# A change to a kernel

A Trainium2 kernel in raw Bass. Each change is traced through the code before it is run; then its result is given, and at the end why.

## The inputs

From the reference program:

~~~python
kernel_name = 'mk_conv_seq_d1_conv_nchw512_2362bf'
_drawn_inputs = setup_inputs
def setup_inputs(seed: int = 0):
    np.random.seed(seed)
    _w = jnp.asarray
    def _rec_inputs():
        import jax
        import jax.numpy as jnp
        _gk = jax.random.key(seed)
        x = 7.22e-05 + 1 * jax.random.normal(jax.random.fold_in(_gk, 1), (16, 512, 32, 32), jnp.float32)
        return x
    x = _rec_inputs()
    def _L0_conv_setup():
        import jax, jax.numpy as jnp
        import numpy as np
        N_HEADS = 8
        N_GROUPS = 32
        EPS = 1e-05
        key = jax.random.key(seed)
        ks = jax.random.split(key, 3)
        B, C, H, W = (16, 512, 32, 32)
        x = jax.random.normal(ks[0], (B, C, H, W), dtype=jnp.float32)
        gn_w = jnp.ones((C,), dtype=jnp.float32)
        gn_b = jnp.zeros((C,), dtype=jnp.float32)
        qkv_w = jax.random.normal(ks[1], (3 * C, C), dtype=jnp.float32) * (1.0 / np.sqrt(C))
        qkv_b = jnp.zeros((3 * C,), dtype=jnp.float32)
        proj_w = jax.random.normal(ks[2], (C, C), dtype=jnp.float32) * (1.0 / np.sqrt(C))
        proj_b = jnp.zeros((C,), dtype=jnp.float32)
        return {'x': x, 'gn_w': gn_w, 'gn_b': gn_b, 'qkv_w': qkv_w, 'qkv_b': qkv_b, 'proj_w': proj_w, 'proj_b': proj_b}
    _L0_conv_all = _L0_conv_setup()
    _L0_conv_in = {k: v for k, v in _L0_conv_all.items() if k in ('gn_w', 'gn_b', 'qkv_w', 'qkv_b', 'proj_w', 'proj_b', )}
    del _L0_conv_all
    return {
        "x": x,
        "L0_conv_gn_w": _L0_conv_in["gn_w"],
        "L0_conv_gn_b": _L0_conv_in["gn_b"],
        "L0_conv_qkv_w": _L0_conv_in["qkv_w"],
        "L0_conv_qkv_b": _L0_conv_in["qkv_b"],
        "L0_conv_proj_w": _L0_conv_in["proj_w"],
        "L0_conv_proj_b": _L0_conv_in["proj_b"],
    }
def setup_inputs(seed=0):
    import zlib
    import numpy as np
    out = dict(_drawn_inputs(seed))
    spreads = {'L0_conv_gn_w': (1.0, 0.6),
     'L0_conv_gn_b': (0.0, 0.1),
     'L0_conv_qkv_b': (0.0, 0.1),
     'L0_conv_proj_b': (0.0, 0.1)}
    factors = {}
    for name, (base, spread) in spreads.items():
        noise = np.random.default_rng([zlib.crc32(name.encode()), seed]).standard_normal(out[name].shape)
        drawn = base * np.exp(spread * noise) if base else spread * noise
        out[name] = jnp.asarray(drawn.astype(out[name].dtype))
    for name, factor in factors.items():
        out[name] = (out[name] * factor).astype(out[name].dtype)
    return out
~~~

## The kernel

This version passes the check below. Parts that the changes do not touch are left out, as marked.

~~~python
from contextlib import ExitStack
import concourse.bass as bass
from concourse import mybir
F32 = mybir.dt.float32
F16 = mybir.dt.float16
U32 = mybir.dt.uint32
ALU = mybir.AluOpType
ACT = mybir.ActivationFunctionType
AX = mybir.AxisListType
RMAX = bass.bass_isa.ReduceOp.max
P = 128
HEADS = 8
GROUPS = 32
EPS = 1e-5
HI, LO = 0, 1
XS = 2.0 ** 7
ROW = 2.0 ** 14
TOP = 2.0 ** 15
PS = 2.0 ** 14
SLOTS = ([("proj", n, m) for n in range(2) for m in range(4)]
         + [("qk", 2, n) for n in range(4)] + [("qk", 3, n) for n in range(4)]
         + [("v", s, 0) for s in range(8)]
         + [("qk", 0, n) for n in range(4)] + [("qk", 1, n) for n in range(4)])
AHEAD = 16
HEAD_START = SLOTS[AHEAD:AHEAD + 12]
FIRST_SLOTS = SLOTS[AHEAD + 12:]
W_ORDER = [8, 9, 10, 11, 4, 5, 6, 7, 0, 1, 2, 3]
STACK = [0, 1, 0, 2]
SUM_STEPS = [2, 3, 4, 6]
MEAN_STEP = 7
SQUARE_STEPS = [8, 10, 11, 12]
VAR_STEP = 15
RSQRT_STEP = 16
NORM_STEPS = [18, 20, 22, 24]
PARTS_STEPS = [20, 22, 24, 28]
def filler_number(b, slot):
    if isinstance(b, int) and b == 0 and slot < 8:
        return 12 + slot
    return b * 32 + 8 + slot
def kernel_body(nc, x, gn_w, gn_b, qkv_w, qkv_b, proj_w, proj_b, out):
    B, C, HH, WW = x.shape
    T = HH * WW
    D = C // HEADS
    KC = C // P
    PAIRS = HEADS // 2
    ST = T // P
    STEPS = HEADS * ST
    TG = 2 * P
    CPG = C // GROUPS
    assert (C, T, D, KC, STEPS, CPG) == (512, 1024, 64, 4, 64, 16) and B % 2 == 0
    assert CPG * T == 2 ** 14
    xr_v = x.rearrange("b c h w -> b c (h w)")
    out_v = out.rearrange("b c h w -> b c (h w)")
    with ExitStack() as ctx:
        def sb(name, shape, dt):
            return ctx.enter_context(nc.sbuf_tensor(name, shape, dt))
        def sem(name):
            return ctx.enter_context(nc.semaphore(name))
        Wqkv = sb("Wqkv", [P, 2, KC, 3 * C], F16)
        Wp = sb("Wp", [P, 2, KC, C], F16)
        XN = sb("XN", [P, 2, 2, KC, T], F16)
        xc = sb("xc", [P, KC, T], F32)
        V = sb("V", [P, 2, 2, ST, C], F16)
        PT = sb("PT", [P, 2, 2, ST, P], F16)
        Pr = sb("Pr", [P, T], F32)
        yf = sb("yf", [P, 512], F32)
        nat = sb("nat", [P, 2, 2, 512], F16)
        QK = sb("QK", [P, 3, 3, 2, T], F16)
        QS, KH, KL = QK[:, 0], QK[:, 1], QK[:, 2]
        AT = sb("AT", [P, 2, KC, T], F16)
        on = sb("on", [P, 4, D], F32)
        at = sb("at", [P, TG], F32)
        xres = sb("xres", [P, 2, 512], F32)
        id32 = sb("id32", [P, P], F32)
        gavg = sb("gavg", [P, P], F32)
        acc = sb("acc", [P, 2, 4], F32)
        rinv = sb("rinv", [P, 2, 4], F32)
        nmax = sb("nmax", [P, 4], F32)
        nbias = sb("nbias", [P, 4], F32)
# ... lines 80 to 90 left out
        bound = sb("bound", [P, 12], F32)
        dots = sb("dots", [P, 12], F32)
        tmp = sb("tmp", [P, 12], F32)
        omega = sb("omega", [P, 12], F32)
        top2 = sb("top2", [P, 2], F32)
        gtop = sb("gtop", [P, 2], F32)
        borrowed = QK[:].rearrange("p a b c d -> p (a b c d)").bitcast(F32)
        wn = borrowed[:, 0:12 * C].rearrange("p (m c) -> p m c", c=C)
        wpn = borrowed[:, 12 * C:16 * C].rearrange("p (m c) -> p m c", c=C)
        borrowed_v = V[:].rearrange("p a b c d -> p (a b c d)").bitcast(F32)
        prod = borrowed_v[:, 0:12 * C].rearrange("p (m c) -> p m c", c=C)
        gw = borrowed_v[:, 12 * C:13 * C]
        gb = borrowed_v[:, 13 * C:14 * C]
        diag = borrowed_v[:, 14 * C:15 * C].rearrange("p (m c) -> p m c", c=P)
        ones = borrowed_v[:, 15 * C:15 * C + P]
        unused = AT[:].rearrange("p a b t -> p (a b t)").rearrange("p (n c) -> p n c", c=512)
        SC = ctx.enter_context(nc.psum_tensor("SC", [P, 2, T], F32))
        TP = ctx.enter_context(nc.psum_tensor("TP", [P, ST, P], F32))
        AV = ctx.enter_context(nc.psum_tensor("AV", [P, 2, TG], F32))
        FB = ctx.enter_context(nc.psum_tensor("FB", [P, 512], F32))
        TPB = TP[:, 0:4, :].rearrange("p c t -> p (c t)")
        wbank = SC[:].rearrange("p a (b m c) -> p (a b) m c", b=2, c=P)
        gn_loaded = sem("gn_loaded")
        w_loaded = [sem(f"w_loaded{c}") for c in range(3)]
        bias_loaded = sem("bias_loaded")
        wp_loaded = sem("wp_loaded")
        consts = sem("consts")
        w_times_gn = sem("w_times_gn")
        w_summed = sem("w_summed")
        omega_ready = sem("omega_ready")
        scaled_act = sem("scaled_act")
        scaled_dve = sem("scaled_dve")
        tops = sem("tops")
        v_bounds = sem("v_bounds")
        v_bounds_wide = sem("v_bounds_wide")
        wp_scaled = sem("wp_scaled")
        w_turned = sem("w_turned")
        w_hi = sem("w_hi")
        w_lo = sem("w_lo")
        xc_loaded = [sem(f"xc_loaded{c}") for c in range(KC)]
        res_loaded = [sem(f"res_loaded{c}") for c in range(2)]
        stored = [sem(f"stored{c}") for c in range(2)]
        stacked = [sem(f"stacked{c}") for c in range(2)]
        stat_in = sem("stat_in")
        stat_out = sem("stat_out")
        stat_read = sem("stat_read")
        guessed = sem("guessed")
        norm_ready = sem("norm_ready")
        xy_done = sem("xy_done")
        xn_done = sem("xn_done")
# ... lines 141 to 145 left out
        xh_done = sem("xh_done")
        yh_done = sem("yh_done")
# ... lines 148 to 156 left out
        filler_out = sem("filler_out")
        dve_chain = sem("dve_chain")
        pool_chain = sem("pool_chain")
        block = ctx.enter_context(nc.Block())
        def wait(eng, s, value):
            if not isinstance(value, int) or value > 0:
                eng.wait_ge(s, value)
        def apart(eng, *values):
            for value in values:
                if not isinstance(value, int):
                    eng.compute_val(value)
            eng.wait_ge(consts, 2)
        class Chain:
            def __init__(self, eng, s):
                self.eng, self.sem, self.base, self.n, self.alone = eng, s, 0, 0, False
            def __call__(self, ins):
                self.n += 1
                ins.then_inc(self.sem, 1)
                if self.alone:
                    apart(self.eng, self.base + self.n)
                self.eng.wait_ge(self.sem, self.base + self.n)
        def run_batches(eng, batch, chain=None):
            batch(0, 0, True, False)
            if chain:
                before = chain.n
            with eng.Fori(0, B // 2 - 1) as j:
                if chain:
                    chain.base, chain.n = before + j * (2 * chain.per_batch), 0
                batch(j * 2 + 1, 1, False, False)
                batch(j * 2 + 2, 0, False, False)
                if chain:
                    assert chain.n == 2 * chain.per_batch, (chain.n, chain.per_batch)
            if chain:
                chain.base, chain.n = 0, before + (B - 2) * chain.per_batch
            batch(B - 1, 1, False, True)
        def slots_of(b, first, last):
            found = {}
            for s, item in enumerate(SLOTS):
                if first and s < 4:
                    found[s] = (FIRST_SLOTS[s], 0)
                if first and s < 8 or last and s >= AHEAD:
                    continue
                found[s] = (item, -1 if item[0] == "proj" else 1 if s >= AHEAD else 0)
            return found
        @block.sync
        def _(sp):
            sp.dma_start(gw, gn_w.partition_broadcast(P)).then_inc(gn_loaded, 16)
            sp.dma_start(gb, gn_b.partition_broadcast(P)).then_inc(gn_loaded, 16)
            w_rows = qkv_w.rearrange("(q a k r) c -> a k r q c", a=2, k=3, r=D)
            b_rows = qkv_b.rearrange("(q a k r) -> a k r q", a=2, k=3, r=D)
            for kind in (2, 1, 0):
                for a in range(2):
                    sp.dma_start(wn[a * D:(a + 1) * D, kind * 4:kind * 4 + 4, :], w_rows[a, kind]) \
                        .then_inc(w_loaded[kind], 16)
            for kc in range(KC):
                sp.dma_start(xc[:, kc, :], xr_v[0, kc * P:(kc + 1) * P, :]).then_inc(xc_loaded[kc], 16)
            for kind in range(3):
                for a in range(2):
                    sp.dma_start(bq[a * D:(a + 1) * D, kind * 4:kind * 4 + 4], b_rows[a, kind],
                                 allow_slow_non_contiguous=True).then_inc(bias_loaded, 16)
            sp.dma_start(bp[:], proj_b.rearrange("(m p) -> p m", p=P), allow_slow_non_contiguous=True) \
                .then_inc(bias_loaded, 16)
            sp.dma_start(wpn, proj_w.rearrange("(m p) c -> p m c", p=P)).then_inc(wp_loaded, 16)
            def load_chunks(X):
                for kc in range(KC):
                    apart(sp, X * 4 + (kc - 3))
                    wait(sp, xn_done, X * 4 + (kc - 3))
                    sp.dma_start(xc[:, kc, :], xr_v[X, kc * P:(kc + 1) * P, :]).then_inc(xc_loaded[kc], 16)
            def load_residual(b, i):
                n, m = i // 4, i % 4
                sp.dma_start(xres[:, i % 2, :], xr_v[b, m * P:(m + 1) * P, n * 512:(n + 1) * 512]) \
                    .then_inc(res_loaded[i % 2], 16)
            def store(b, i, F):
                n, m = i // 4, i % 4
                apart(sp, F + 1)
                sp.wait_ge(filler_out, F + 1)
                sp.dma_start(out_v[b, m * P:(m + 1) * P, n * 512:(n + 1) * 512], xres[:, i % 2, :]) \
                    .then_inc(stored[i % 2], 16)
                apart(sp, b * 64 + 16 * (i // 2 + 1))
                sp.wait_ge(stored[i % 2], b * 64 + 16 * (i // 2 + 1))
            def stack_qk(b, pair, n, F):
                kind, half = n // 2, n % 2
                cols = slice(half * 512, half * 512 + 512)
                buf = STACK[pair]
                scored = b * STEPS + [-16, -32, 16, 0][pair]
                apart(sp, F + 1, scored)
                sp.wait_ge(filler_out, F + 1)
                wait(sp, s_done, scored)
                for a in range(2):
                    rows = slice(a * D, a * D + D)
                    if kind == 0:
                        for part in (HI, LO):
                            sp.dma_start(QS[part * D:part * D + D, buf, a, cols], nat[rows, half, part, :]) \
                                .then_inc(stacked[half], 16)
                    else:
                        for part, dst in ((HI, KH), (LO, KL)):
                            for z in range(2):
                                sp.dma_start(dst[z * D:z * D + D, buf, a, cols], nat[rows, half, part, :]) \
                                    .then_inc(stacked[half], 16)
            for i in range(2):
                load_residual(0, i)
            for F, item in enumerate(HEAD_START):
                if item[0] == "qk":
                    stack_qk(0, item[1], item[2], F)
            def batch(b, par, first, last):
                if not last:
                    load_chunks(b + 1)
                for s, (item, off) in slots_of(b, first, last).items():
                    F = filler_number(b, s)
                    if item[0] == "proj":
                        store(b - 1, s, F)
                        load_residual(b - 1 if s < 6 else b, (s + 2) % 8)
                    if item[0] == "qk":
                        stack_qk(b + off, item[1], item[2], F)
            run_batches(sp, batch)
            for s in range(8):
                store(B - 1, s, filler_number(B - 1, AHEAD + s))
                if s < 6:
                    load_residual(B - 1, s + 2)
        @block.tensor
        def _(pe):
            def w_transposes(n):
                if n >= 4:
                    pe.wait_ge(w_lo, n - 3)
                if n < 12:
                    pe.wait_ge(scaled_dve if n % 2 else scaled_act, n // 2 + 1)
                    src = wn[:, W_ORDER[n], :]
                else:
                    pe.wait_ge(wp_scaled, 1)
                    src = wpn[:, n - 12, :]
                for kc in range(KC):
                    last = nc.tensor.transpose(wbank[:, n % 4, kc, :], src[:, kc * P:(kc + 1) * P], id32[:])
                last.then_inc(w_turned, 1)
            def filler(F, item, b, par, part_of, bank=FB[:], read=None):
                kind, i0, i1 = item
                if part_of == 0:
                    wait(pe, y_done, F if read is None else read)
                    if kind == "proj" and i1 == 0:
                        pe.wait_ge(at_done, b * 16 + (14 if i0 == 0 else 16))
                for kc in (0, 1) if part_of == 0 else (2, 3):
                    if kind == "v" and i0 == 0:
                        pe.wait_ge(xn_done, b * 4 + (kc + 1))
                    for ps, pm in ((HI, HI), (HI, LO), (LO, HI)):
                        if kind == "qk":
                            m = (i1 // 2) * 4 + i0
                            lhsT = Wqkv[:, ps, kc, m * P:(m + 1) * P]
                            rhs = XN[:, par, pm, kc, (i1 % 2) * 512:(i1 % 2) * 512 + 512]
# ... lines 304 to 313 left out
            def group_average(X, stage):
                pe.wait_ge(stat_in, X * 2 + (stage + 1))
                nc.tensor.matmul(AV[:, 1, 0:KC], gavg[:], sums[:, stage, :], start=True, stop=True) \
                    .then_inc(stat_out, 1)
            def scores(b, i, first_tile):
                pair, u, j, a = i // 16, (i // 4) % 4, (i % 4) // 2, i % 2
                t0 = (2 * u + j) * P
                if i % 16 == 0:
                    for half in range(2):
                        pe.wait_ge(stacked[half], b * (192 * PAIRS) + 192 * (pair + 1))
                if not (first_tile and i < 2):
                    pe.wait_ge(e_done, b * STEPS + (i - 1))
                for half in range(2):
                    for K, start in ((KH, True), (KL, False)):
# ... lines 328 to 332 left out
            def transposes(b, i):
                pe.wait_ge(e_done, b * STEPS + (i + 1))
                wait(pe, pl_done, b * STEPS + i)
                for c in range(ST):
                    last = nc.tensor.transpose(TP[:, c, :], Pr[:, c * P:(c + 1) * P], id32[:])
                last.then_inc(t_done, 1)
            def weighted_sum(b, i, par):
                h = 2 * (i // 16) + i % 2
                if i == 0:
                    pe.wait_ge(filler_out, 8 if isinstance(b, int) and b == 0 else b * 32)
                if i % 4 == 0:
                    wait(pe, on_done, b * 16 + i // 4)
                if i % 4 == 1:
                    wait(pe, at_read, b * 16 + i // 4)
                for c in range(ST):
                    for pp, pv in ((HI, HI), (HI, LO), (LO, HI)):
                        last = nc.tensor.matmul(AV[:, 0, (i % 4) * D:(i % 4) * D + D], PT[:, i % 2, pp, c, :],
                                                V[:, par, pv, c, h * D:(h + 1) * D],
                                                start=(c == 0 and pp == pv), stop=(c == ST - 1 and pp == LO))
                if i % 4 == 3:
                    last.then_inc(av_done, 1)
            def outputs_transposed(count):
                pe.wait_ge(on_done, count + 1)
                for j in range(2):
                    last = nc.tensor.transpose(AV[:, 1, j * P:(j + 1) * P],
                                               on[:, 2 * j:2 * j + 2, :].rearrange("p a d -> p (a d)"), id32[:])
                last.then_inc(ot_done, 1)
            pe.wait_ge(consts, 2)
            for n in range(4):
                w_transposes(n)
            group_average(0, 0)
            for n in range(4, 8):
                w_transposes(n)
            pe.wait_ge(stat_read, 1)
            group_average(0, 1)
            for n in range(8, 12):
                w_transposes(n)
            for F, item in enumerate(HEAD_START):
                for part_of in range(2):
                    filler(F, item, 0, 0, part_of, TPB if F % 2 else FB[:], F - 1)
                if F == 0:
                    pe.wait_ge(stat_read, 2)
                    pe.wait_ge(v_bounds, 1)
                    nc.tensor.matmul(AV[:].rearrange("p a t -> p (a t)"), ones,
                                     diag.rearrange("p m c -> p (m c)"), start=True, stop=True) \
# ... lines 378 to 382 left out
            def batch(b, par, first, last):
                slots = slots_of(b, first, last)
                for i in range(STEPS):
                    if i + 1 < STEPS:
                        scores(b, i + 1, first)
                    elif not last:
                        scores(b + 1, 0, False)
                    s = i // 2
                    if s in slots:
                        item, off = slots[s]
                        filler(filler_number(b, s), item, b + off, (par + off) % 2, i % 2)
                    transposes(b, i)
                    if i - 1 in (MEAN_STEP, VAR_STEP) and not last:
                        pe.wait_ge(stat_read, b * 2 + (3 if i - 1 == MEAN_STEP else 4))
                    if i > 0:
                        weighted_sum(b, i - 1, par)
                    elif not first:
                        weighted_sum(b - 1, STEPS - 1, 1 - par)
                    if i % 4 == 1 and not (first and i < 4):
                        outputs_transposed(b * 16 + (i // 4 - 1))
                    if i in (MEAN_STEP, VAR_STEP) and not last:
                        group_average(b + 1, (i == VAR_STEP) * 1)
            run_batches(pe, batch)
            pe.wait_ge(pl_done, B * STEPS)
            weighted_sum(B - 1, STEPS - 1, 1)
            outputs_transposed(B * 16 - 1)
            for s in range(8):
                F = filler_number(B - 1, AHEAD + s)
# ... lines 411 to 413 left out
        def _(act):
            def w_parts_hi(n):
                act.wait_ge(w_turned, n + 1)
                m = W_ORDER[n] if n < 12 else n - 12
                dst = (Wqkv if n < 12 else Wp)[:, HI, :, m * P:(m + 1) * P]
                nc.scalar.activation(dst, wbank[:, n % 4], ACT.Copy).then_inc(w_hi, 1)
            def numerators(b, i):
                act.wait_ge(nb_done, b * STEPS + (i + 1))
                nc.scalar.activation(Pr[:], SC[:, i % 2, :], ACT.Exp, bias=nbias[:, i % 4:i % 4 + 1],
                                     scale=sscale[:, 0:1],
                                     accum_out=acc[:, (i // 4) % 2, i % 4:i % 4 + 1]).then_inc(e_done, 1)
            def outputs_read(count, pair):
                act.wait_ge(ot_done, count + 1)
                wait(act, at_done, count)
                nc.scalar.activation(at[:], AV[:, 1, :], ACT.Identity, bias=bq[:, 8 + pair:9 + pair]) \
                    .then_inc(at_read, 1)
            def sum_pass(X, par, stage, kc):
                if stage == 0:
                    act.wait_ge(xc_loaded[kc], X * 16 + 16)
                    if kc == 0:
                        wait(act, filler_psum, (X - 2) * 32 + 24)
                elif kc == 0:
                    act.wait_ge(stat_read, X * 2 + 1)
                ins = nc.scalar.activation(XN[:, par, HI, kc, :], xc[:, kc, :],
                                           ACT.Square if stage else ACT.Identity,
                                           bias=ngm[:, kc:kc + 1] if stage else 0.0,
                                           accum_out=sums[:, stage, kc:kc + 1])
                if kc == KC - 1:
                    ins.then_inc(stat_in, 1)
            def normalised_hi(X, par, kc):
                act.wait_ge(xy_done, X * 4 + (kc + 1))
                nc.scalar.activation(XN[:, par, HI, kc, :], xc[:, kc, :], ACT.Copy).then_inc(xh_done, 1)
            def filler_hi(F, item, b, par):
                kind, i0, i1 = item
                if kind == "proj":
                    return
                act.wait_ge(y_done, F + 1)
                if kind == "v":
                    hi = V[:, par, HI, i0, :]
                    if i0 == 0:
                        wait(act, av_done, (b - 1) * 16)
                else:
                    half = i1 % 2
                    hi = nat[:, half, HI, :]
                    wait(act, stacked[half], b * (192 * PAIRS) + (192 * i0 + (64 if i1 >= 2 else 0)))
                nc.scalar.activation(hi, yf[:], ACT.Copy).then_inc(yh_done, 1)
            for n, m in enumerate(W_ORDER):
                act.wait_ge(w_times_gn, n + 1)
                nc.scalar.activation(prod[:, m, :], prod[:, m, :], ACT.Identity, accum_out=dots[:, m:m + 1])
                nc.scalar.activation(unused[:, n, :], wn[:, m, :], ACT.Abs, accum_out=bound[:, m:m + 1]) \
                    .then_inc(w_summed, 1)
            act.wait_ge(omega_ready, 1)
            for n in range(0, 12, 2):
                m = W_ORDER[n]
                nc.scalar.activation(wn[:, m, :], wn[:, m, :], ACT.Identity, scale=omega[:, m:m + 1]) \
                    .then_inc(scaled_act, 1)
            for kc in range(KC):
                sum_pass(0, 0, 0, kc)
            for n in range(4):
                w_parts_hi(n)
            for kc in range(KC):
                sum_pass(0, 0, 1, kc)
            for n in range(4, 12):
                w_parts_hi(n)
            for kc in range(KC):
                normalised_hi(0, 0, kc)
            for F, item in enumerate(HEAD_START):
                filler_hi(F, item, 0, 0)
                if F == 5:
# ... lines 483 to 485 left out
            def batch(b, par, first, last):
                slots = slots_of(b, first, last)
                for i in range(STEPS):
                    if i % 4 == 2 and not (first and i < 4):
                        outputs_read(b * 16 + (i // 4 - 1), (i // 4 - 1) % 16 // 4)
                    act.wait_ge(t_done, b * STEPS + (i + 1))
                    nc.scalar.activation(PT[:, i % 2, HI], TP[:], ACT.Copy, scale=PS).then_inc(ph_done, 1)
                    if i + 1 < STEPS:
                        numerators(b, i + 1)
                    elif not last:
                        numerators(b + 1, 0)
                    if i % 2 == 1 and i // 2 in slots:
                        item, off = slots[i // 2]
                        filler_hi(filler_number(b, i // 2), item, b + off, (par + off) % 2)
                    if not last:
                        for kc in range(KC):
                            if i == SUM_STEPS[kc]:
                                sum_pass(b + 1, 1 - par, 0, kc)
                            if i == SQUARE_STEPS[kc]:
                                sum_pass(b + 1, 1 - par, 1, kc)
                            if i == PARTS_STEPS[kc]:
                                normalised_hi(b + 1, 1 - par, kc)
# ... lines 508 to 510 left out
        def _(dve):
            v = nc.vector
            chain = Chain(dve, dve_chain)
            chain.per_batch = DVE_CHAIN
            dve.wait_ge(gn_loaded, 32)
            for n, m in enumerate(W_ORDER):
                if n % 4 == 0:
                    dve.wait_ge(w_loaded[m // 4], 32)
                v.tensor_tensor(prod[:, m, :], wn[:, m, :], gb, ALU.mult)
                v.tensor_tensor(wn[:, m, :], wn[:, m, :], gw, ALU.mult).then_inc(w_times_gn, 1)
            dve.wait_ge(w_summed, 12)
            dve.wait_ge(bias_loaded, 7 * 16)
            chain(v.tensor_tensor(bq[:], bq[:], dots[:], ALU.add))
            chain(v.tensor_scalar(tmp[:], bq[:], -1.0, None, ALU.mult))
            chain(v.tensor_tensor(tmp[:], tmp[:], bq[:], ALU.max))
            chain(v.scalar_tensor_tensor(bound[:], bound[:], XS, tmp[:], ALU.mult, ALU.add))
            chain(v.tensor_scalar(bound[:], bound[:], 1e-30, None, ALU.max))
            chain(v.reciprocal(omega[:], bound[:]))
            chain(v.tensor_scalar(omega[:], omega[:], ROW * XS, None, ALU.mult))
            dve.sem_inc(omega_ready, 1)
            for n in range(1, 12, 2):
                m = W_ORDER[n]
                v.tensor_scalar(wn[:, m, :], wn[:, m, :], omega[:, m:m + 1], None, ALU.mult) \
                    .then_inc(scaled_dve, 1)
            v.tensor_reduce(top2[:], bound[:, 0:8].rearrange("p (k m) -> p k m", k=2), AX.X, ALU.max) \
                .then_inc(tops, 1)
            def w_parts_lo(n):
                dve.wait_ge(w_hi, n + 1)
                m = W_ORDER[n] if n < 12 else n - 12
                W = Wqkv if n < 12 else Wp
                cols = slice(m * P, (m + 1) * P)
                v.tensor_tensor(W[:, LO, :, cols], wbank[:, n % 4], W[:, HI, :, cols], ALU.subtract) \
                    .then_inc(w_lo, 1)
            def result_scales():
                dve.wait_ge(tops, 2)
                chain(v.tensor_tensor(sscale[:], gtop[:, 0:1], gtop[:, 1:2], ALU.mult))
                chain(v.tensor_scalar(sscale[:], sscale[:], float(D) ** -0.5 / TOP ** 2, None, ALU.mult))
                chain(v.reciprocal(top2[:], gtop[:]))
                chain(v.tensor_scalar(top2[:], top2[:], TOP, None, ALU.mult))
                for k in range(2):
                    m = slice(4 * k, 4 * k + 4)
                    chain(v.tensor_scalar(cq[:, m], bound[:, m], top2[:, k:k + 1], 1.0 / (XS * ROW * XS),
                                          ALU.mult, ALU.mult))
                    chain(v.tensor_scalar(bq[:, m], bq[:, m], top2[:, k:k + 1], None, ALU.mult))
                chain(v.tensor_scalar(tmp[:, 8:12], omega[:, 8:12], TOP / (ROW * XS), None, ALU.mult))
                chain(v.tensor_tensor(bq[:, 8:12], bq[:, 8:12], tmp[:, 8:12], ALU.mult))
            def v_bound_diagonals():
                v.memset(ones, 1.0)
                for p in range(PAIRS):
                    last = v.tensor_scalar(diag[:, p, :], id32[:], bound[:, 8 + p:9 + p], None, ALU.mult)
                last.then_inc(v_bounds, 1)
            def proj_times_bounds():
                dve.wait_ge(wp_loaded, 16)
                dve.wait_ge(v_bounds_wide, 1)
                brow = AV[:].rearrange("p a t -> p (a t)").unsqueeze(1).to_broadcast([P, 4, C])
                chain(v.tensor_tensor(wpn, wpn, brow, ALU.mult))
            def proj_sums():
                chain(v.tensor_reduce(cp[:], wpn, AX.X, ALU.add, apply_absolute_value=True))
                chain(v.tensor_scalar(cp[:], cp[:], 1e-30, None, ALU.max))
                chain(v.reciprocal(tmp[:, 0:4], cp[:]))
                chain(v.tensor_scalar(tmp[:, 0:4], tmp[:, 0:4], ROW, None, ALU.mult))
                chain(v.tensor_scalar(cp[:], cp[:], 1.0 / (ROW * TOP), None, ALU.mult))
            def proj_rows_scaled():
                v.tensor_tensor(wpn, wpn, tmp[:, 0:4].unsqueeze(2).to_broadcast([P, 4, C]), ALU.mult) \
                    .then_inc(wp_scaled, 1)
            def group_mean(X):
                dve.wait_ge(stat_out, X * 2 + 1)
                wait(dve, xy_done, X * 4)
                v.tensor_scalar(ngm[:], AV[:, 1, 0:KC], -1.0, None, ALU.mult).then_inc(stat_read, 1)
            def group_variance(X):
                dve.wait_ge(stat_out, X * 2 + 2)
                v.tensor_scalar(na[:], AV[:, 1, 0:KC], EPS, None, ALU.add).then_inc(stat_read, 1)
                dve.wait_ge(stat_read, X * 2 + 2)
                v.tensor_scalar(hv[:], na[:], -0.5, None, ALU.mult)
                chain(v.tensor_scalar(ny[:].bitcast(U32), na[:].bitcast(U32), 1, None,
                                      ALU.logical_shift_right))
                v.tensor_scalar(ny[:].bitcast(U32), ny[:].bitcast(U32), -1.0, 1597463007.0,
                                ALU.mult, ALU.add).then_inc(guessed, 1)
            def scaled_filler(F, item, bank=FB[:]):
                kind, i0, i1 = item
                dve.wait_ge(filler_psum, F + 1)
                wait(dve, filler_out, F)
                if kind == "v":
                    ins = v.tensor_scalar(yf[:], bank, TOP / (XS * ROW * XS), None, ALU.mult)
                elif kind == "qk":
                    m = (i1 // 2) * 4 + i0
                    ins = v.tensor_scalar(yf[:], bank, cq[:, m:m + 1], bq[:, m:m + 1], ALU.mult, ALU.add)
                else:
                    ins = v.tensor_scalar(yf[:], bank, cp[:, i1:i1 + 1], bp[:, i1:i1 + 1], ALU.mult, ALU.add)
                ins.then_inc(y_done, 1)
            def row_max(b, i):
                dve.wait_ge(s_done, b * STEPS + (i + 1))
                q = i % 4
                chain(v.tensor_reduce(nmax[:, q:q + 1], SC[:, i % 2, :], AX.X, ALU.max, negate=True))
                v.tensor_scalar(nbias[:, q:q + 1], nmax[:, q:q + 1], sscale[:, 0:1], None, ALU.mult) \
                    .then_inc(nb_done, 1)
            def normalised_outputs(count, gpar):
                dve.wait_ge(av_done, count + 1)
                dve.wait_ge(ri_done, count + 1)
                wait(dve, ot_done, count)
                v.scalar_tensor_tensor(on[:], AV[:, 0, :].rearrange("p (k d) -> p k d", d=D), 1.0 / PS,
                                       rinv[:, gpar, :].unsqueeze(2).to_broadcast([P, 4, D]),
                                       ALU.mult, ALU.mult).then_inc(on_done, 1)
            def normalised(X, kc):
                dve.wait_ge(norm_ready, X + 1)
                v.tensor_scalar(xc[:, kc, :], xc[:, kc, :], ngm[:, kc:kc + 1], rs[:, kc:kc + 1],
                                ALU.add, ALU.mult).then_inc(xy_done, 1)
            def reciprocals(count, gpar):
                dve.wait_ge(e_done, (count + 1) * 4)
                v.reciprocal(rinv[:, gpar, :], acc[:, gpar, :]).then_inc(ri_done, 1)
            group_mean(0)
            for n in range(4):
                w_parts_lo(n)
            group_variance(0)
            for n in range(4, 12):
                w_parts_lo(n)
            for kc in range(KC):
                normalised(0, kc)
            v_bound_diagonals()
            result_scales()
            between = {0: proj_times_bounds, 1: proj_sums, 2: proj_rows_scaled}
            for F, item in enumerate(HEAD_START):
                scaled_filler(F, item, TPB if F % 2 else FB[:])
                if F in between:
                    between[F]()
                if F == 5:
                    for n in range(12, 16):
                        w_parts_lo(n)
            row_max(0, 0)
            def batch(b, par, first, last):
                slots = slots_of(b, first, last)
                for i in range(STEPS):
                    g, k = i // 4, i % 4
                    if k == 1 and not (first and g < 1):
                        normalised_outputs(b * 16 + (g - 1), (g - 1) % 2)
                    if i - 1 == MEAN_STEP and not last:
                        group_mean(b + 1)
                    if i - 1 == VAR_STEP and not last:
                        group_variance(b + 1)
                    if i + 1 < STEPS:
                        row_max(b, i + 1)
                    elif not last:
                        row_max(b + 1, 0)
                    if i % 2 == 1 and i // 2 in slots:
                        scaled_filler(filler_number(b, i // 2), slots[i // 2][0])
                    if k == 0 and not (first and g < 1):
                        reciprocals(b * 16 + (g - 1), (g - 1) % 2)
                    dve.wait_ge(ph_done, b * STEPS + (i + 1))
                    v.scalar_tensor_tensor(PT[:, i % 2, LO], TP[:], PS, PT[:, i % 2, HI],
                                           ALU.mult, ALU.subtract).then_inc(pl_done, 1)
                    for kc in range(KC):
                        if i == NORM_STEPS[kc] and not last:
                            normalised(b + 1, kc)
# ... lines 664 to 669 left out
        def _(pool):
# ... lines 671 to 682 left out
            chain.alone = True
            pool.wait_ge(tops, 1)
            v.partition_all_reduce(gtop[:], top2[:], P, RMAX).then_inc(tops, 1)
            def inverse_std(X):
                apart(pool, X + 1, X * 4)
                pool.wait_ge(guessed, X + 1)
                wait(pool, xy_done, X * 4)
                for _ in range(4):
                    chain.alone = False
                    chain(v.tensor_tensor(na[:], ny[:], ny[:], ALU.mult))
                    chain.alone = True
                    chain(v.tensor_tensor(na[:], na[:], hv[:], ALU.mult))
                    chain.alone = False
                    chain(v.tensor_scalar(na[:], na[:], 1.5, None, ALU.add))
                    chain.alone = True
                    chain(v.tensor_tensor(ny[:], na[:], ny[:], ALU.mult))
                v.tensor_scalar(rs[:], ny[:], XS, None, ALU.mult).then_inc(norm_ready, 1)
            def normalised_lo(X, par, kc):
                pool.wait_ge(xh_done, X * 4 + (kc + 1))
                v.tensor_tensor(XN[:, par, LO, kc, :], xc[:, kc, :], XN[:, par, HI, kc, :],
                                ALU.subtract).then_inc(xn_done, 1)
            def use_filler(F, item, b, par, parts):
                kind, i0, i1 = item
                if kind == "proj":
                    i = 4 * i0 + i1
                    pool.wait_ge(y_done, F + 1)
                    pool.wait_ge(res_loaded[i % 2], b * 64 + 16 * (i // 2 + 1))
                    ins = v.tensor_tensor(xres[:, i % 2, :], xres[:, i % 2, :], yf[:], ALU.add)
                else:
                    hi, lo = ((V[:, par, HI, i0, :], V[:, par, LO, i0, :]) if kind == "v" else
                              (nat[:, i1 % 2, HI, :], nat[:, i1 % 2, LO, :]))
                    pool.wait_ge(yh_done, parts)
                    ins = v.tensor_tensor(lo, yf[:], hi, ALU.subtract)
                ins.then_inc(filler_out, 1)
            def outputs_parts(count, g, be):
                pair, u = g // 4, g % 4
                cols = slice(u * TG, (u + 1) * TG)
                used = be * 32 + (12 + 4 * (u // 2))
                apart(pool, count + 1, used)
                pool.wait_ge(at_read, count + 1)
                if not (isinstance(be, int) and be == 0):
                    pool.wait_ge(filler_psum, used)
                chain(v.tensor_copy(AT[:, HI, pair, cols], at[:]))
                v.tensor_tensor(AT[:, LO, pair, cols], at[:], AT[:, HI, pair, cols], ALU.subtract) \
                    .then_inc(at_done, 1)
            inverse_std(0)
            for kc in range(KC):
                normalised_lo(0, 0, kc)
            for F, item in enumerate(HEAD_START):
                use_filler(F, item, 0, 0, F + 1)
            def batch(b, par, first, last):
                slots = slots_of(b, first, last)
                for i in range(STEPS):
                    g, k = i // 4, i % 4
                    if i % 2 == 1 and i // 2 in slots:
                        item, off = slots[i // 2]
                        use_filler(filler_number(b, i // 2), item, b + off, (par + off) % 2,
                                   13 + i // 2 if first and i < 8 else b * 24 + (i // 2 + 9))
                    if k == 0 and not (first and g < 2):
                        outputs_parts(b * 16 + (g - 2), (g - 2) % 16, b if g >= 2 else b - 1)
                    if not last:
                        if i == RSQRT_STEP:
                            inverse_std(b + 1)
                        for kc in range(KC):
                            if i == PARTS_STEPS[kc]:
                                normalised_lo(b + 1, 1 - par, kc)
            run_batches(pool, batch, chain)
            for g in (14, 15):
                outputs_parts(16 * (B - 1) + g, g, B - 1)
            for s in range(8):
                use_filler(filler_number(B - 1, AHEAD + s), SLOTS[s], B - 1, 1, None)
DVE_CHAIN = 65
POOL_CHAIN = 32
_INS = ["x", "L0_conv_gn_w", "L0_conv_gn_b", "L0_conv_qkv_w", "L0_conv_qkv_b", "L0_conv_proj_w", "L0_conv_proj_b"]
def kernel(**inputs):
    import numpy as _np
    import concourse.bacc as _bacc
    from concourse import mybir as _mybir
    from concourse.bass_utils import run_bass_kernel_spmd as _run
    nc = _bacc.Bacc("TRN2", target_bir_lowering=False, num_devices=1)
    arrays, args = {}, []
    for name in _INS:
        a = _np.ascontiguousarray(inputs[name])
        arrays[f"in_{name}_dram"] = a
        args.append(nc.dram_tensor(f"in_{name}_dram", a.shape, _mybir.dt.from_np(a.dtype), kind="ExternalInput").ap())
    shape = inputs["x"].shape
    args.append(nc.dram_tensor("out_dram", shape, _mybir.dt.from_np(_np.dtype("float32")), kind="ExternalOutput").ap())
    kernel_body(nc, *args)
    r = _run(nc, [arrays], core_ids=[0])
    return r.results[0]["out_dram"]
~~~

## The check

Each version is built for the chip and then run in the instruction-level simulator with its race detector on. The run must end, and the outputs must be finite and agree with the reference within bounds. A version can fail by a data race, a semaphore race, a deadlock, NaN or inf, wrong values, a read of memory that it has not written, or a refusal by the build. The simulator fills memory that was never written with NaN and refuses most reads of bytes that still belong to an earlier tile.

## Change 1, to the kernel above

~~~diff
--- before.py
+++ after.py
@@ -22,7 +22,7 @@
          + [("v", s, 0) for s in range(8)]
          + [("qk", 0, n) for n in range(4)] + [("qk", 1, n) for n in range(4)])
 AHEAD = 16
-HEAD_START = SLOTS[AHEAD:AHEAD + 12]
+HEAD_START = SLOTS[AHEAD + 8:AHEAD + 12] + SLOTS[AHEAD:AHEAD + 8]
 FIRST_SLOTS = SLOTS[AHEAD + 12:]
 W_ORDER = [8, 9, 10, 11, 4, 5, 6, 7, 0, 1, 2, 3]
 STACK = [0, 1, 0, 2]
@@ -70,7 +70,7 @@
         AT = sb("AT", [P, 2, KC, T], F16)
         on = sb("on", [P, 4, D], F32)
         at = sb("at", [P, TG], F32)
-        xres = sb("xres", [P, 2, 512], F32)
+        xres = sb("xres", [P, 8, 512], F32)
         id32 = sb("id32", [P, P], F32)
         gavg = sb("gavg", [P, P], F32)
         acc = sb("acc", [P, 2, 4], F32)
@@ -96,7 +96,7 @@
         gtop = sb("gtop", [P, 2], F32)
         borrowed = QK[:].rearrange("p a b c d -> p (a b c d)").bitcast(F32)
         wn = borrowed[:, 0:12 * C].rearrange("p (m c) -> p m c", c=C)
-        wpn = borrowed[:, 12 * C:16 * C].rearrange("p (m c) -> p m c", c=C)
+        wpn = PT[:].rearrange("p a b c t -> p (a b c t)").bitcast(F32).rearrange("p (m c) -> p m c", c=C)
         borrowed_v = V[:].rearrange("p a b c d -> p (a b c d)").bitcast(F32)
         prod = borrowed_v[:, 0:12 * C].rearrange("p (m c) -> p m c", c=C)
         gw = borrowed_v[:, 12 * C:13 * C]
@@ -117,9 +117,7 @@
         consts = sem("consts")
         w_times_gn = sem("w_times_gn")
         w_summed = sem("w_summed")
-        omega_ready = sem("omega_ready")
-        scaled_act = sem("scaled_act")
-        scaled_dve = sem("scaled_dve")
+        w_scaled = sem("w_scaled")
         tops = sem("tops")
         v_bounds = sem("v_bounds")
         v_bounds_wide = sem("v_bounds_wide")
@@ -128,8 +126,8 @@
         w_hi = sem("w_hi")
         w_lo = sem("w_lo")
         xc_loaded = [sem(f"xc_loaded{c}") for c in range(KC)]
-        res_loaded = [sem(f"res_loaded{c}") for c in range(2)]
-        stored = [sem(f"stored{c}") for c in range(2)]
+        res_loaded = [sem(f"res_loaded{c}") for c in range(8)]
+        stored = [sem(f"stored{c}") for c in range(8)]
         stacked = [sem(f"stacked{c}") for c in range(2)]
         stat_in = sem("stat_in")
         stat_out = sem("stat_out")
@@ -224,16 +222,16 @@
                     sp.dma_start(xc[:, kc, :], xr_v[X, kc * P:(kc + 1) * P, :]).then_inc(xc_loaded[kc], 16)
             def load_residual(b, i):
                 n, m = i // 4, i % 4
-                sp.dma_start(xres[:, i % 2, :], xr_v[b, m * P:(m + 1) * P, n * 512:(n + 1) * 512]) \
-                    .then_inc(res_loaded[i % 2], 16)
+                apart(sp, b * 16)
+                wait(sp, stored[i], b * 16)
+                sp.dma_start(xres[:, i, :], xr_v[b, m * P:(m + 1) * P, n * 512:(n + 1) * 512]) \
+                    .then_inc(res_loaded[i], 16)
             def store(b, i, F):
                 n, m = i // 4, i % 4
                 apart(sp, F + 1)
                 sp.wait_ge(filler_out, F + 1)
-                sp.dma_start(out_v[b, m * P:(m + 1) * P, n * 512:(n + 1) * 512], xres[:, i % 2, :]) \
-                    .then_inc(stored[i % 2], 16)
-                apart(sp, b * 64 + 16 * (i // 2 + 1))
-                sp.wait_ge(stored[i % 2], b * 64 + 16 * (i // 2 + 1))
+                sp.dma_start(out_v[b, m * P:(m + 1) * P, n * 512:(n + 1) * 512], xres[:, i, :]) \
+                    .then_inc(stored[i], 16)
             def stack_qk(b, pair, n, F):
                 kind, half = n // 2, n % 2
                 cols = slice(half * 512, half * 512 + 512)
@@ -253,8 +251,6 @@
                             for z in range(2):
                                 sp.dma_start(dst[z * D:z * D + D, buf, a, cols], nat[rows, half, part, :]) \
                                     .then_inc(stacked[half], 16)
-            for i in range(2):
-                load_residual(0, i)
             for F, item in enumerate(HEAD_START):
                 if item[0] == "qk":
                     stack_qk(0, item[1], item[2], F)
@@ -265,21 +261,22 @@
                     F = filler_number(b, s)
                     if item[0] == "proj":
                         store(b - 1, s, F)
-                        load_residual(b - 1 if s < 6 else b, (s + 2) % 8)
+                    if 8 <= s < 16:
+                        load_residual(b, s - 8)
                     if item[0] == "qk":
                         stack_qk(b + off, item[1], item[2], F)
             run_batches(sp, batch)
             for s in range(8):
                 store(B - 1, s, filler_number(B - 1, AHEAD + s))
-                if s < 6:
-                    load_residual(B - 1, s + 2)
+            for s in range(8):
+                sp.wait_ge(stored[s], B * 16)
         @block.tensor
         def _(pe):
             def w_transposes(n):
                 if n >= 4:
                     pe.wait_ge(w_lo, n - 3)
                 if n < 12:
-                    pe.wait_ge(scaled_dve if n % 2 else scaled_act, n // 2 + 1)
+                    pe.wait_ge(w_scaled, n + 1)
                     src = wn[:, W_ORDER[n], :]
                 else:
                     pe.wait_ge(wp_scaled, 1)
@@ -294,7 +291,7 @@
                     if kind == "proj" and i1 == 0:
                         pe.wait_ge(at_done, b * 16 + (14 if i0 == 0 else 16))
                 for kc in (0, 1) if part_of == 0 else (2, 3):
-                    if kind == "v" and i0 == 0:
+                    if isinstance(F, int) and F == 0 or kind == "v" and i0 == 0:
                         pe.wait_ge(xn_done, b * 4 + (kc + 1))
                     for ps, pm in ((HI, HI), (HI, LO), (LO, HI)):
                         if kind == "qk":
@@ -339,7 +336,7 @@
             def weighted_sum(b, i, par):
                 h = 2 * (i // 16) + i % 2
                 if i == 0:
-                    pe.wait_ge(filler_out, 8 if isinstance(b, int) and b == 0 else b * 32)
+                    pe.wait_ge(filler_out, 12 if isinstance(b, int) and b == 0 else b * 32)
                 if i % 4 == 0:
                     wait(pe, on_done, b * 16 + i // 4)
                 if i % 4 == 1:
@@ -361,11 +358,11 @@
             for n in range(4):
                 w_transposes(n)
             group_average(0, 0)
-            for n in range(4, 8):
+            for n in range(4, 6):
                 w_transposes(n)
             pe.wait_ge(stat_read, 1)
             group_average(0, 1)
-            for n in range(8, 12):
+            for n in range(6, 12):
                 w_transposes(n)
             for F, item in enumerate(HEAD_START):
                 for part_of in range(2):
@@ -462,18 +459,13 @@
                 nc.scalar.activation(prod[:, m, :], prod[:, m, :], ACT.Identity, accum_out=dots[:, m:m + 1])
                 nc.scalar.activation(unused[:, n, :], wn[:, m, :], ACT.Abs, accum_out=bound[:, m:m + 1]) \
                     .then_inc(w_summed, 1)
-            act.wait_ge(omega_ready, 1)
-            for n in range(0, 12, 2):
-                m = W_ORDER[n]
-                nc.scalar.activation(wn[:, m, :], wn[:, m, :], ACT.Identity, scale=omega[:, m:m + 1]) \
-                    .then_inc(scaled_act, 1)
             for kc in range(KC):
                 sum_pass(0, 0, 0, kc)
-            for n in range(4):
+            for n in range(2):
                 w_parts_hi(n)
             for kc in range(KC):
                 sum_pass(0, 0, 1, kc)
-            for n in range(4, 12):
+            for n in range(2, 12):
                 w_parts_hi(n)
             for kc in range(KC):
                 normalised_hi(0, 0, kc)
@@ -527,13 +519,10 @@
             chain(v.tensor_scalar(bound[:], bound[:], 1e-30, None, ALU.max))
             chain(v.reciprocal(omega[:], bound[:]))
             chain(v.tensor_scalar(omega[:], omega[:], ROW * XS, None, ALU.mult))
-            dve.sem_inc(omega_ready, 1)
-            for n in range(1, 12, 2):
+            def w_rows_scaled(n):
                 m = W_ORDER[n]
                 v.tensor_scalar(wn[:, m, :], wn[:, m, :], omega[:, m:m + 1], None, ALU.mult) \
-                    .then_inc(scaled_dve, 1)
-            v.tensor_reduce(top2[:], bound[:, 0:8].rearrange("p (k m) -> p k m", k=2), AX.X, ALU.max) \
-                .then_inc(tops, 1)
+                    .then_inc(w_scaled, 1)
             def w_parts_lo(n):
                 dve.wait_ge(w_hi, n + 1)
                 m = W_ORDER[n] if n < 12 else n - 12
@@ -618,17 +607,33 @@
             def reciprocals(count, gpar):
                 dve.wait_ge(e_done, (count + 1) * 4)
                 v.reciprocal(rinv[:, gpar, :], acc[:, gpar, :]).then_inc(ri_done, 1)
+            for n in range(6):
+                w_rows_scaled(n)
             group_mean(0)
-            for n in range(4):
+            for n in range(6, 12):
+                w_rows_scaled(n)
+            v.tensor_reduce(top2[:], bound[:, 0:8].rearrange("p (k m) -> p k m", k=2), AX.X, ALU.max) \
+                .then_inc(tops, 1)
+            for n in range(2):
                 w_parts_lo(n)
             group_variance(0)
-            for n in range(4, 12):
+            for n in range(2, 12):
                 w_parts_lo(n)
-            for kc in range(KC):
-                normalised(0, kc)
+            def first_normalised_lo(kc):
+                dve.wait_ge(xh_done, kc + 1)
+                v.tensor_tensor(XN[:, 0, LO, kc, :], xc[:, kc, :], XN[:, 0, HI, kc, :], ALU.subtract) \
+                    .then_inc(xn_done, 1)
+            normalised(0, 0)
+            normalised(0, 1)
+            first_normalised_lo(0)
+            normalised(0, 2)
+            first_normalised_lo(1)
+            normalised(0, 3)
+            first_normalised_lo(2)
+            first_normalised_lo(3)
+            result_scales()
             v_bound_diagonals()
-            result_scales()
-            between = {0: proj_times_bounds, 1: proj_sums, 2: proj_rows_scaled}
+            between = {1: proj_times_bounds, 2: proj_sums, 3: proj_rows_scaled}
             for F, item in enumerate(HEAD_START):
                 scaled_filler(F, item, TPB if F % 2 else FB[:])
                 if F in between:
@@ -687,7 +692,7 @@
                 apart(pool, X + 1, X * 4)
                 pool.wait_ge(guessed, X + 1)
                 wait(pool, xy_done, X * 4)
-                for _ in range(4):
+                for _ in range(3):
                     chain.alone = False
                     chain(v.tensor_tensor(na[:], ny[:], ny[:], ALU.mult))
                     chain.alone = True
@@ -706,8 +711,8 @@
                 if kind == "proj":
                     i = 4 * i0 + i1
                     pool.wait_ge(y_done, F + 1)
-                    pool.wait_ge(res_loaded[i % 2], b * 64 + 16 * (i // 2 + 1))
-                    ins = v.tensor_tensor(xres[:, i % 2, :], xres[:, i % 2, :], yf[:], ALU.add)
+                    pool.wait_ge(res_loaded[i], b * 16 + 16)
+                    ins = v.tensor_tensor(xres[:, i, :], xres[:, i, :], yf[:], ALU.add)
                 else:
                     hi, lo = ((V[:, par, HI, i0, :], V[:, par, LO, i0, :]) if kind == "v" else
                               (nat[:, i1 % 2, HI, :], nat[:, i1 % 2, LO, :]))
@@ -726,8 +731,6 @@
                 v.tensor_tensor(AT[:, LO, pair, cols], at[:], AT[:, HI, pair, cols], ALU.subtract) \
                     .then_inc(at_done, 1)
             inverse_std(0)
-            for kc in range(KC):
-                normalised_lo(0, 0, kc)
             for F, item in enumerate(HEAD_START):
                 use_filler(F, item, 0, 0, F + 1)
             def batch(b, par, first, last):
@@ -752,7 +755,7 @@
             for s in range(8):
                 use_filler(filler_number(B - 1, AHEAD + s), SLOTS[s], B - 1, 1, None)
 DVE_CHAIN = 65
-POOL_CHAIN = 32
+POOL_CHAIN = 28
 _INS = ["x", "L0_conv_gn_w", "L0_conv_gn_b", "L0_conv_qkv_w", "L0_conv_qkv_b", "L0_conv_proj_w", "L0_conv_proj_b"]
 def kernel(**inputs):
     import numpy as _np
~~~

### Trace

1. Hunks in order.
- `HEAD_START` becomes qk pair 0 (n 0..3) at F=0..3, then v 0..7 at F=4..11.
- `xres` has 8 slots, and `res_loaded` and `stored` 8 semaphores each.
- `wpn` moves from QK to PT.
- `omega_ready`, `scaled_act` and `scaled_dve` give way to `w_scaled`.
- SP: residual loads move to slots 8..15, `store` drops its wait, and a final wait loop is added.
- PE: `w_scaled` wait, extra `xn_done` wait at F==0, `filler_out` 12, group average 1 after six transposes.
- ACT: row scaling is removed and the head hi parts split 2/10.
- DVE: all rows scaled, `tops` later, head lo parts of XN, `result_scales` first, `between` at 1..3.
- Pool: three Newton steps, eight-slot residual, no head `normalised_lo`, `POOL_CHAIN` 28.

2. Does `wpn` fit PT and stay untouched? PT holds 2·2·8·128 = 4096 f16 = 8192 B, which is 2048 f32 = 4·512. The first PT write is in ACT's batch after `t_done` 1. PE makes that increment in `transposes(0, 0)`, after every head instruction, including its transposes of `wpn`. DVE's writes of `wpn` precede them through `wp_scaled`. No overlap in time.

3. QK is now overwritten from F=0. `wn` is bytes 0..24575; QS buffer 0 starts at 0, KH buffer 0 at 12288, KL buffer 0 at 24576 (where the old `wpn` began, now free). `stack_qk` waits `filler_out` 1, reached through `y_done` and `filler_psum` from PE filler 0. That filler is issued after `w_transposes(11)`, and matmuls complete in order by the Trainium skill's TensorE page. ACT's Abs reads end before `w_summed` 12, and DVE's scaling before `w_scaled` 12. The stack DMA is behind all of them.

4. Weights for filler 0: m = 0, which is n = 8 in `W_ORDER`. The last transpose waits only for `w_lo` 8, while m=0 needs `w_lo` 9. Is Wqkv column 0 ready? The new condition makes F==0 wait `xn_done` 1. Its only possible source in the head is `first_normalised_lo(0)` on DVE, queued after `w_parts_lo(11)` in a FIFO engine. It also waits `xh_done` 1, which ACT gives after `w_parts_hi(11)`. So both HI and LO of all twelve blocks are in place. Had Pool still made that increment, the link to DVE would have run through `xy_done`; either way it holds.

5. XN parts in the head. DVE: `normalised(0,0)`, `normalised(0,1)`, then lo(0) waits `xh_done` 1. ACT gives it from `xy_done` 1, already incremented, so no cycle. lo(0) reads `xc` written on the same engine; the DRAIN is not enough by the VectorE page, but the path `xy_done` → ACT → `xh_done` is a real wait. lo(3) waits `xh_done` 4 likewise. PE filler 0 waits `xn_done` 1,2 in part 0 and 3,4 in part 1, matching kc. SP's `load_chunks(1)` waits 1..4, so `xc[kc]` is reloaded only after lo(kc). Pool's later `xn_done` 5 needs `xh_done` 5, behind the new load and DVE's `normalised(1)`: the two incrementing engines are ordered.

6. Row scaling on DVE. `omega` ends in a chained wait. ACT's reads of `wn` are covered by `w_summed` 12, and DVE's own gw products by the same path. `w_scaled` counts 1..12 in n order, and PE waits n+1.

7. Head deadlock check.
- DVE scales 0..5, then `group_mean` waits `stat_out` 1. PE turns 0..3 (`w_scaled` 4) and averages on `stat_in` 1 from ACT's sums, which no longer wait for `omega_ready`.
- DVE scales 6..11, increments `tops`, does lo 0,1 from `w_hi` 1,2. ACT does those before its square pass.
- PE turns 4,5 with `w_lo` 1,2 and `w_scaled` 6, then averages on `stat_in` 2. ACT's squares need `stat_read` 1, given.
- DVE `group_variance` waits `stat_out` 2: reached. PE n=6 then needs `w_lo` 3, which DVE gives after the variance. n=11 needs 8. Each step has a supplier.
- ACT reads a wbank after `w_turned`, DVE after `w_hi`, and PE rewrites it only after its `w_lo`, so no bank is shared between engines without an order.

8. Scales. `result_scales` now precedes `scaled_filler(0)`, which reads `cq[:, 0:1]` and `bq[:, 0:1]`; all are chained. It waits `tops` 2, and Pool's all-reduce comes before `inverse_std(0)`. `v_bound_diagonals` comes before DVE waits for any filler, so PE's `v_bounds` wait after filler 0 is met. AV is read in `proj_times_bounds` after filler 1.

9. Lines 378 to 382, 483 to 485 and part of `filler` and `scores` are left out. `wp_scaled` now comes after `scaled_filler(3)` rather than 2. If PE turned `wpn` right after filler 2 it would wait for ever; right after any of fillers 3 to 5 it would not. The position is unseen. DVE and F==5 show the consuming parts at 5, and the verdict does not rest on a guess here.

10. AV and V in batch 0. The first `weighted_sum` waits `filler_out` 12, and the v fillers end at F=11, so 12 is the right count. It also follows DVE's AV read. V par 0 occupies bytes 0..16383 of V, over `prod`, dead since `w_summed`; `diag` at 28672 and `ones` at 30720 are untouched by par 0.

11. nat in the head: ACT at F=2 waits `stacked[0]` 64, that is 4 DMAs of 16 from n=0; n=2 adds 128, giving 192 for the pair. SP issues n=0 on `filler_out` 1. F=3 is the same for half 1. `yh_done` goes up once per filler, so Pool's F+1 is right.

12. Residuals. Batch 0 loads slot i at s=8+i with value 0, no wait. Batch 1 slot i: Pool waits `res_loaded[i]` 16 (b=0), adds, and SP stores on `filler_out`. At s=8+i of batch 1, SP waits `stored[i]` 16 before reloading. Middle b: 16b against b earlier stores. Last: load at B-1 waits 16(B-1), the tail stores bring 16B, and the final loop waits 16B. Each increment is behind the previous wait, so no count is ambiguous. `slots_of` keeps 8..15 in first and last batches.

13. Chain: outputs 16 plus 3·4 = 28, matching. Newton from about 3.4e-2 error: 1.7e-3, 5e-6, then below fp32 rounding. Three steps suffice.

14. Space: the printed large tensors with new `xres` (16384 B) sum to 24576+8192+32768+16384+32768+8192+4096+2048+4096+36864+16384+1024+1024+16384+1024 = 205824 B; the small ones add some hundreds. The usable space is about 208 KiB, leaving about 6 KiB. Semaphores grow by 10.

15. Weighing: no printed line opens a race or a cycle. The riskiest new access is filler 0's read of Wqkv block m=0, closed by `xn_done` now coming from DVE after `w_parts_lo(11)`. The remaining doubt is PE's unseen position of the `wpn` transposes. The forecast is a pass.

Verdict before the run: it passes the check (chance of passing: 86 in 100).

### Result

The version passed the check.

## Why change 1 passed

A near version failed with a data race:

~~~text
RaceCondition: Single-core race (core 0)
READ(V) without proper synchronization with prior op WRITE(V) which is Pool instruction #38, but this READ is only synchronized with Pool instructions through #37.
Prior Instruction I-19381 :  PL TensorTensor wait:S[yh_done]>=12 out=[dt.float16@V_set+7680:[[16384, 128], [1, 512]]] in=[dt.float32@yf_set:[[512, 128], [1, 512]], dt.float16@V_set+3584:[[16384, 128], [1, 512]]] op=AluOpType.subtract  update:S[filler_out]++1
[cut]
~~~

From that version to this one:

~~~diff
--- before.py
+++ after.py
@@ -337,5 +337,5 @@
                 h = 2 * (i // 16) + i % 2
                 if i == 0:
-                    pe.wait_ge(filler_out, 8 if isinstance(b, int) and b == 0 else b * 32)
+                    pe.wait_ge(filler_out, 12 if isinstance(b, int) and b == 0 else b * 32)
                 if i % 4 == 0:
                     wait(pe, on_done, b * 16 + i // 4)
~~~

The reordered `HEAD_START` is the delicate place. It puts the eight v items at F=4..11, where they were F=0..7 before. `weighted_sum` of batch 0, i=0, reads `V[:, par, pv, c, ...]` for every c from 0 to 7, HI and LO. Its guard must therefore reach the last v increment: `pe.wait_ge(filler_out, 12 ...)`.

With 8, the wait covers only four qk and four v items. The near run names a Pool write at `V_set+7680`. V's LO half starts at 8·512 = 4096, and 4096 + 7·512 = 7680, so it is slot 7, F=11. The `yh_done>=12` wait agrees. The read was ordered only through Pool #37. Likely this came indirectly: `scaled_filler(11)` waits `filler_out` 11 on DVE, and PE follows DVE through `nb_done` and `e_done`. That chain covers F=10 but never F=11.

In the original kernel 8 was enough, since F=7 was the last v. The rule, from the code and confirmed by the message, is that the wait must count the increment of the last write of the data read, or a later one from which that write's completion follows.

On a chip. No chip run of this version is shown, and a pass in the simulator leaves that open.

The trace in hindsight. The forecast was right. Step 10 decided it: "the v fillers end at F=11, so 12 is the right count". Step 15 named another access as riskiest, the read of block m=0, but step 10 had already closed the one that the near run broke. Step 9 rested on left-out lines: the position of PE's `wpn` transposes. The pass settles that they do not make a hang, and also that space and the count of 28 hold in the build and simulator.

To carry over. When a change reorders items that share one counting semaphore, recompute every literal threshold from the new index of the last item whose data the waiter reads. Indirect ordering through another engine may cover all items but the last.
